# A change to a kernel

A Trainium2 kernel in raw Bass. Each change is traced through the code before it is run; then its result is given, and at the end why.

## The inputs

From the reference program:

~~~python
kernel_name = 'mk_early_fusion_d1_tok_img1024_r4_230333'
~~~

The reference program's inputs, by name, type and shape:

~~~text
x: float32 [64, 3, 96, 96]
txt: float32 [64, 32, 256]
L0_tok_W_lin: float32 [256, 768]
L0_tok_b_lin: float32 [256]
L0_tok_class_token: float32 [1, 1, 256]
L0_tok_position_embeddings: float32 [1, 37, 256]
L0_attn_W_dq: float32 [256, 64]
L0_attn_W_uq: float32 [64, 256]
L0_attn_q_ln_g: float32 [64]
L0_attn_q_ln_b: float32 [64]
L0_attn_W_dkv: float32 [256, 64]
L0_attn_W_ukv: float32 [64, 512]
L0_attn_kv_ln_g: float32 [64]
L0_attn_kv_ln_b: float32 [64]
L0_attn_W_o: float32 [256, 256]
L0_ffn_w12: float32 [8, 1024, 256]
L0_ffn_w3: float32 [8, 256, 512]
L0_ffn_gate_w: float32 [8, 256]
~~~

## The kernel

This version passes the check below. Parts that the changes do not touch are left out, as marked.

~~~python
import concourse.bass as bass
from concourse import mybir
from contextlib import ExitStack
P = 128
BATCH, IMG, TXT = 64, 36, 32
S = 1 + IMG + TXT
TOKENS = BATCH * S
TOKEN_TILES = -(-TOKENS // P)
PADDED = TOKEN_TILES * P
D = 256
F = 768
FK = F // P
DK = D // P
IMG_TOKENS = BATCH * IMG
PER_TILE = P // IMG
EMB = PER_TILE * IMG
IMG_TILES = -(-BATCH // PER_TILE)
HEADS, DH = 16, 16
PAIR = 2 * S
PAIRS = HEADS // 2
ROWS = 8
SLOTS = -(-S // ROWS)
KEYS = [3 * ROWS, 6 * ROWS, S]
OFFSETS = [3 * sum(KEYS[:k]) for k in range(3)]
WIDTH = 3 * sum(KEYS)
REACH = S + SLOTS * ROWS
PROJ = D // 4
E = 8
TOP = 2
HID = 512
HK = HID // P
TILES = (TOKENS * TOP - E) // P + E
# ... lines 33 to 36 left out
def build(nc, patches, txt, w_lin, b_lin, cls, pos, w_down, gamma, beta, w_uq, w_uk, w_uv, w_o, w12, w3, gate, out):
# ... lines 38 to 42 left out
    h_rows = nc.dram_tensor("h_rows", [PADDED, D], fp32, kind="Internal").ap()
    normed_rows = nc.dram_tensor("normed_rows", [PADDED, D], fp32, kind="Internal").ap()
    ctx = ExitStack()
    with ctx:
        def sem(name):
            return ctx.enter_context(nc.semaphore(name))
        def sb(stack, name, shape, dt=fp32):
            return stack.enter_context(nc.sbuf_tensor(name, shape, dt))
        def ps(stack, name, shape, dt=fp32):
            return stack.enter_context(nc.psum_tensor(name, shape, dt))
# ... lines 53 to 55 left out
        ident = sb(ctx, "ident", [P, P])
        consts_ready = sem("consts_ready")
        pads_cleared = sem("pads_cleared")
        until_gate(nc, sb, ps, sem, locals())
        route_and_experts(nc, ctx, sb, ps, sem, locals())
def until_gate(nc, sb, ps, sem, env):
    with ExitStack() as ctx:
# ... lines 63 to 70 stand in the diff
        zero_rows = sb(ctx, "zero_rows", [P, D])
        c_t = sb(ctx, "c_t", [P, PADDED])
        rows = sb(ctx, "rows", [P, TOKEN_TILES, D])
        o_t = sb(ctx, "o_t", [P, DK, PADDED])
        v_sb = [sb(ctx, f"v_sb{n}", [S, HEADS // 2, 4, DH]) for n in range(4)]
        p_t = [sb(ctx, f"p_t{n}", [S, SLOTS * P]) for n in range(2)]
        env = {**env, **locals()}
        embed(nc, sb, ps, sem, env)
        compress(nc, sb, ps, sem, env)
        attention(nc, sb, ps, sem, env)
        output(nc, sb, ps, sem, env)
def after(eng, semaphore, value):
    if not (isinstance(value, int) and value <= 0):
        eng.wait_ge(semaphore, value)
# ... lines 85 to 100 left out
def embed(nc, sb, ps, sem, env):
    ALU, ACT = env["ALU"], env["ACT"]
    patches, txt, h_rows, ident = (env[n] for n in ("patches", "txt", "h_rows", "ident"))
    w_down_sb, gamma_sb, beta_sb, absorbed, w_v, w_o_sb, gate_sb, minus_half, o_t, v_sb, p_t = (
        env[n] for n in ("w_down_sb", "gamma_sb", "beta_sb", "absorbed", "w_v", "w_o_sb",
                         "gate_sb", "minus_half", "o_t", "v_sb", "p_t"))
    consts_ready, zero_rows = env["consts_ready"], env["zero_rows"]
    by_batch = h_rows[0:TOKENS, :].rearrange("(b s) d -> b s d", s=S)
    with ExitStack() as ctx:
# ... lines 110 to 114 left out
        cls_sb = sb(ctx, "cls_sb", [BATCH, D])
        cls_pos_sb = sb(ctx, "cls_pos_sb", [BATCH, D])
        ps_emb = [ps(ctx, f"ps_emb{n}", [P, 512])[0:EMB, 0:D] for n in range(2)]
        patch_in = [sem(f"patch_in{n}") for n in range(3)]
        w_lin_in, small_in, base_in = sem("w_lin_in"), sem("small_in"), sem("base_in")
        emb_mm, emb_added = sem("emb_mm"), sem("emb_added")
# ... lines 121 to 130 stand in the diff
            return min(PER_TILE, BATCH - t * PER_TILE)
        @block.sync
        def _(sp):
            sp.dma_start(w_lin_sb[:, :, :], env["w_lin"].rearrange("(k p) d -> p k d", p=P)).then_inc(w_lin_in, 16)
            for t in range(IMG_TILES):
                n = batches(t) * IMG
                if t >= 3:
                    sp.wait_ge(emb_mm, t - 2)
                at = t * FK * EMB
                sp.dma_start(patch_sb[t % 3][:, 0:FK * n], patches[:, at:at + FK * n]).then_inc(patch_in[t % 3], 16)
                if t == 1:
                    sp.dma_start(w_down_sb[:, :, :],
# ... lines 143 to 150 stand in the diff
                                 env["gate"].rearrange("(k p) e -> p k e", p=P)).then_inc(small_in, 16)
# ... lines 152 to 158 stand in the diff
            pool.memset(ident[:, :], 0.0).then_inc(consts_ready, 1)
            pool.wait_ge(consts_ready, 3)
            pool.affine_select(out=ident[:, :], in_=ident[:, :], compare_op=ALU.not_equal, fill=1.0, base=0,
                               pattern=[[-1, P]], channel_multiplier=1).then_inc(consts_ready, 1)
            for n in range(4):
# ... lines 164 to 172 stand in the diff
        def _(act):
            act.dma_start(wq_heads[:, :, :], env["w_uq"]).then_inc(heads_in, 16)
            act.dma_start(wk_heads[:, :, :], env["w_uk"]).then_inc(heads_in, 16)
            act.dma_start(base_sb[:, :], env["b_lin"].to_broadcast([EMB, D])).then_inc(base_in, 16)
            for n in range(PER_TILE):
                act.dma_start(img_pos_sb[n * IMG:(n + 1) * IMG, :], env["pos"][1:1 + IMG, :]).then_inc(base_in, 16)
# ... lines 179 to 188 stand in the diff
                act.wait_ge(emb_added, t + 1)
                for n in range(batches(t)):
# ... lines 191 to 193 left out
            for n in range(2):
                act.wait_ge(emb_stored[n], 16 * sum(batches(t) for t in range(n, IMG_TILES, 2)))
# ... lines 196 to 207 left out
                                  ALU.add).then_inc(emb_added, 1)
        @block.tensor
# ... lines 210 to 219 stand in the diff
                pe.wait_ge(patch_in[t % 3], 16 * (t // 3 + 1))
                if t >= 2:
                    pe.wait_ge(emb_added, t - 1)
                for k in range(FK):
                    mm = pe.matmul(ps_emb[t % 2][0:n, :], patch_sb[t % 3][:, k * n:(k + 1) * n], w_lin_sb[:, k, :],
                                   start=(k == 0), stop=(k == FK - 1))
                mm.then_inc(emb_mm, 1)
def compress(nc, sb, ps, sem, env):
    ALU, ACT = env["ALU"], env["ACT"]
    h_rows, rows, ident, minus_half, w_down_sb, gamma_sb, beta_sb, c_t = (
        env[n] for n in ("h_rows", "rows", "ident", "minus_half", "w_down_sb", "gamma_sb", "beta_sb", "c_t"))
    with ExitStack() as ctx:
# ... lines 232 to 250 left out
        N = TOKEN_TILES
        HEAD, ALL = 7, N + 4
# ... lines 253 to 259 left out
        def _(sp):
            def body(s, quarter, active):
                par = quarter % 2
                if active(0):
                    if not isinstance(s, int) or s >= 2:
                        sp.wait_ge(loaded[par], parity_count(1, s - 2, par))
                    src = h_rows[s * P:(s + 1) * P, :] if isinstance(s, int) else h_rows[bass.ds(s * P, P), :]
                    sp.dma_start(row_of(rows, s), src).then_inc(loaded[par], 16)
# ... lines 268 to 297 left out
        def _(pe):
            def body(s, quarter, active):
                par = quarter % 2
                if active(2):
                    pe.wait_ge(xt_copied, s - 1)
                    after(pe, cn_ready, s - 5)
                    for k in range(DK):
                        mm = pe.matmul(ps_down[(quarter - 2) % 4], xn_t[par][:, k, :], w_down_sb[:, k, :], start=(k == 0),
                                       stop=(k == DK - 1))
                    mm.then_inc(down_done, 1)
                if active(4):
                    pe.wait_ge(cn_ready, s - 3)
                    after(pe, ct_copied, s - 5)
                    pe.transpose(ps_ct[par], cn[par][:, :], ident[:, :]).then_inc(ct_done, 1)
                if active(1):
                    pe.wait_ge(xn_ready, s)
                    after(pe, xt_copied, s - 2)
                    for k in range(DK):
                        mm = pe.transpose(ps_xt[1 - par][:, k, :], xn[1 - par][:, k * P:(k + 1) * P], ident[:, :])
                    mm.then_inc(xt_done, 1)
            run(pe, body)
        @block.vector
        def _(dve):
            def body(s, quarter, active):
# ... lines 322 to 326 left out
                if active(1):
                    dve.wait_ge(rstd1_done, s)
                    after(dve, xt_done, s - 2)
                    dve.tensor_scalar(xn[1 - par][:, :], row_of(rows, s - 1), mv1[1 - par][:, 0:1],
                                      rstd1[1 - par][:, 0:1], ALU.subtract, ALU.mult).then_inc(xn_ready, 1)
# ... lines 332 to 360 left out
def attention(nc, sb, ps, sem, env):
    ALU, ACT, AX = env["ALU"], env["ACT"], env["AX"]
    absorbed, w_v, c_t, o_t, v_sb, p_t, ident = (
# ... lines 364 to 370 stand in the diff
        lane_i = sb(ctx, "lane_i", [P, 2], env["i32"])
        lane = sb(ctx, "lane", [P, 3])
        masked = sb(ctx, "masked", [P, WIDTH])
        probs = [sb(ctx, f"probs{n}", [P, WIDTH]) for n in range(4)]
        row_max = sb(ctx, "row_max", [P, SLOTS])
        row_sum = sb(ctx, "row_sum", [P, SLOTS])
        inv_sum = [sb(ctx, f"inv_sum{n}", [P, SLOTS]) for n in range(2)]
# ... lines 378 to 385 stand in the diff
        v_done, v_copied = sem("v_done"), sem("v_copied")
        scores_done = sem("scores_done")
        zero_marked, masked_done, max_done, shifted, exp_done = (
            sem("zero_marked"), sem("masked_done"), sem("max_done"), sem("shifted"), sem("exp_done"))
# ... lines 390 to 396 stand in the diff
                body(s, s % 4, lambda k: 0 <= s - k < BATCH)
        def by_slot(tile, k):
            return tile[:, OFFSETS[k]:OFFSETS[k] + 3 * KEYS[k]].rearrange("p (j c) -> p j c", j=3)
        @block.sync
        def _(sp):
            out, zero_rows, pads_cleared = (env[n] for n in ("out", "zero_rows", "pads_cleared"))
            W3, early_in = env["W3"], sem("early_in")
# ... lines 404 to 411 stand in the diff
                                 env["w3"][e].rearrange("(c p) d -> p c d", p=P)).then_inc(early_in, 16)
                    sp.dma_start(env["W12"][0][:, e * 2 * HID:(e + 1) * 2 * HID],
                                 env["w12"][e, 0:P, :]).then_inc(early_in, 16)
            sp.wait_ge(early_in, 16 * E * 2)
            sp.dma_start(out[PADDED:OUT_ROWS, :], zero_rows[0:OUT_ROWS - PADDED, 0:D]).then_inc(pads_cleared, 16)
            sp.wait_ge(pads_cleared, 16)
        @block.gpsimd
        def _(pool):
# ... lines 420 to 423 left out
            def body(s, quarter, active):
                par = quarter % 2
                if active(3):
# ... lines 427 to 430 left out
                    for k in range(3):
                        last = pool.tensor_tensor(
                            by_slot(x, k), by_slot(x, k),
                            inv_sum[1 - par][:, 3 * k:3 * k + 3].unsqueeze(2).to_broadcast([P, 3, KEYS[k]]), ALU.mult)
                    last.then_inc(probs_ready, 1)
            run(pool, body)
        @block.scalar
        def _(act):
# ... lines 439 to 446 stand in the diff
                    for a in range(2):
                        last = act.activation(
                            g_sb[quarter // 2][:, a, :, h:h + 2, :].rearrange("p j h q -> p h j q"),
# ... lines 450 to 486 stand in the diff
            def body(s, quarter, active):
# ... lines 488 to 558 stand in the diff
        def _(dve):
            dve.wait_ge(ranks_made, 4)
# ... lines 561 to 570 left out
            def body(s, quarter, active):
                par = quarter % 2
                if active(2):
                    b, x = s - 2, probs[(quarter - 2) % 4]
                    dve.wait_ge(scores_done, b + 1)
                    dve.scalar_tensor_tensor(masked[:, :], ps_s[par][:, 0:WIDTH], 0.0, blocked[:, :], ALU.is_equal,
                                             ALU.max).then_inc(zero_marked, 1)
                if active(3):
                    b3, x3 = s - 3, probs[(quarter - 3) % 4]
                    dve.wait_ge(exp_done, b3 + 1)
                    for k in range(3):
                        last = dve.tensor_reduce(row_sum[:, 3 * k:3 * k + 3], by_slot(x3, k), AX.X, ALU.add)
# ... lines 583 to 589 stand in the diff
                    dve.wait_ge(sum_done, b3 + 1)
                    after(dve, probs_ready, s - 4)
# ... lines 592 to 604 left out
def output(nc, sb, ps, sem, env):
    ALU, ACT = env["ALU"], env["ACT"]
    normed_rows = env["normed_rows"]
    out, rows, scores_all, ident, minus_half, w_o_sb, gate_sb, o_t = (
        env[n] for n in ("out", "rows", "scores_all", "ident", "minus_half", "w_o_sb", "gate_sb", "o_t"))
    with ExitStack() as ctx:
# ... lines 611 to 628 left out
        N = TOKEN_TILES
        HEAD, ALL = 7, N + 4
# ... lines 631 to 637 left out
        def _(sp):
            def body(s, par, active):
                if active(1):
                    sp.wait_ge(h_out_ready, s)
                    b = s - 1
                    dst = out[b * P:(b + 1) * P, :] if isinstance(b, int) else out[bass.ds(b * P, P), :]
                    sp.dma_start(dst, h_out[1 - par][:, :]).then_inc(h_stored[1 - par], 16)
                if active(2):
                    sp.wait_ge(xn2_ready, s - 1)
                    b = s - 2
                    dst = normed_rows[b * P:(b + 1) * P, :] if isinstance(b, int) else normed_rows[bass.ds(b * P, P), :]
                    sp.dma_start(dst, xn2[par][:, :]).then_inc(xn2_stored[par], 16)
# ... lines 650 to 662 left out
        def _(act):
            def body(s, par, active):
                if active(0):
                    after(act, wo_done, s - 1)
                    src = o_t[:, :, s * P:(s + 1) * P] if isinstance(s, int) else o_t[:, :, bass.ds(s * P, P)]
                    act.activation(o_tile[par][:, :, :], src, ACT.Copy).then_inc(o_ready, 1)
                if active(3):
                    act.wait_ge(x2t_done, s - 2)
                    after(act, gate_done, s - 4)
                    act.activation(xn2_t[1 - par][:, :, :], ps_x2t[1 - par], ACT.Copy).then_inc(x2t_copied, 1)
            run(act, body)
        @block.tensor
        def _(pe):
            def body(s, par, active):
                if active(0):
                    pe.wait_ge(o_ready, s + 1)
                    after(pe, h_out_ready, s - 1)
                    for k in range(DK):
                        mm = pe.matmul(ps_wo[par], o_tile[par][:, k, :], w_o_sb[:, k, :], start=(k == 0),
                                       stop=(k == DK - 1))
                    mm.then_inc(wo_done, 1)
                if active(2):
                    pe.wait_ge(xn2_ready, s - 1)
                    after(pe, x2t_copied, s - 3)
                    for k in range(DK):
                        mm = pe.transpose(ps_x2t[par][:, k, :], xn2[par][:, k * P:(k + 1) * P], ident[:, :])
                    mm.then_inc(x2t_done, 1)
                if active(3):
                    pe.wait_ge(x2t_copied, s - 2)
                    after(pe, gate_copied, s - 4)
                    for k in range(DK):
                        mm = pe.matmul(ps_gate[1 - par], xn2_t[1 - par][:, k, :], gate_sb[:, k, :], start=(k == 0),
                                       stop=(k == DK - 1))
                    mm.then_inc(gate_done, 1)
            run(pe, body)
        @block.vector
        def _(dve):
            def body(s, par, active):
# ... lines 701 to 706 left out
                if active(2):
# ... lines 708 to 710 left out
                    dve.tensor_scalar(xn2[par][:, :], h_out[par][:, :], mv2[par][:, 0:1], rstd2[par][:, 0:1], ALU.subtract,
                                      ALU.mult).then_inc(xn2_ready, 1)
# ... lines 713 to 716 left out
                if active(4):
                    b = s - 4
                    dve.wait_ge(gate_done, b + 1)
                    dst = (scores_all[:, b, :] if isinstance(b, int)
                           else scores_all[:, bass.ds(b, 1), :].rearrange("p a e -> p (a e)"))
                    dve.tensor_copy(dst, ps_gate[par]).then_inc(gate_copied, 1)
# ... lines 723 to 727 left out
def route_and_experts(nc, outer, sb, ps, sem, env):
# ... lines 729 to 734 stand in the diff
        tie_rank = sb(ctx, "tie_rank", [P, E])
        before = sb(ctx, "before", [P, P])
        ones = sb(ctx, "ones", [P, P])
        iota_i = sb(ctx, "iota_i", [P, P], i32)
        token_i = sb(ctx, "token_i", [P, NT], i32)
        first = [sb(ctx, f"first{n}", [P, NT, E]) for n in range(TOP)]
        work = sb(ctx, "work", [P, NT, E])
# ... lines 742 to 745 left out
        both = sb(ctx, "both", [P, NT, E])
# ... lines 747 to 751 left out
        slot_f = sb(ctx, "slot_f", [P, TOP, NT])
        slot_i = sb(ctx, "slot_i", [P, TOP, NT], i32)
        tile_no = sb(ctx, "tile_no", [P, TILES])
        token_f = sb(ctx, "token_f", [P, NT])
        prob = sb(ctx, "prob", [P, TOP, NT])
        slot_tile_i = sb(ctx, "slot_tile_i", [P, TOP, NT], i32)
        slot_tile = sb(ctx, "slot_tile", [P, TOP, NT])
# ... lines 759 to 766 stand in the diff
        target_i = sb(ctx, "target_i", [P, TILES], i32)
        tile_expert = sb(ctx, "tile_expert", [1, TILES])
        tile_expert_i = sb(ctx, "tile_expert_i", [1, TILES], i32)
# ... lines 770 to 772 left out
        x_t = [sb(ctx, f"x_t{n}", [P, DK, P]) for n in range(2)]
# ... lines 774 to 784 left out
        ps_owner = ps_h[1][:, 0, 0:2 * TILES]
# ... lines 786 to 795 left out
        w_staged, gate_done = sem("w_staged"), sem("moe_gate_done")
# ... lines 797 to 810 stand in the diff
        block = ctx.enter_context(nc.Block())
        @block.gpsimd
        def _(pool):
            pool.iota(token_i[:, :], pattern=[[P, NT]], base=1, channel_multiplier=1).then_inc(made, 1)
            pool.iota(iota_i[:, 0:E], pattern=[[-1, E]], base=E, channel_multiplier=0).then_inc(made, 1)
            pool.iota(iota_i[:, E:E + TILES], pattern=[[1, TILES]], base=0, channel_multiplier=0).then_inc(made, 1)
# ... lines 817 to 819 left out
            pool.wait_ge(made, 6)
# ... lines 821 to 831 stand in the diff
                pool.indirect_dma_start(
                    out=x_in[par][:, :], out_offset=None, in_=normed_rows[:, :],
                    in_offset=bass.IndirectOffsetOnAxis(ap=source[par][:, 0:1], axis=0),
# ... lines 835 to 838 left out
            def body(s, par, active):
                if active(-AHEAD):
                    known = s + AHEAD + 1 if isinstance(s, int) else pool.to_reg(s + AHEAD + 1)
                    turned = s + 1 if isinstance(s, int) else pool.to_reg(s + 1)
                    pool.wait_ge(slots_ready, 1)
                    pool.wait_ge(source_known, known)
                    pool.wait_ge(xt_done, turned)
# ... lines 846 to 861 left out
            pool.wait_ge(y_added, 16 * TILES)
        @block.vector
        def _(dve):
# ... lines 865 to 878 left out
            scores = scores_all
            for n in range(TOP):
# ... lines 881 to 885 left out
                if n == 0:
                    link(dve.scalar_tensor_tensor(rest[:, :, :], first[0][:, :, :], MASKED, scores_all[:, :, :],
                                                  ALU.mult, ALU.add))
                    scores = rest
            link(dve.tensor_tensor(both[:, :, :], first[0][:, :, :], first[1][:, :, :], ALU.add))
            dve.memset(both[TOKENS - (NT - 1) * P:P, NT - 1, :], 0.0).then_inc(both_ready, 1)
# ... lines 892 to 912 left out
            for n in range(TOP):
                link(dve.tensor_tensor(work[:, :, :], work2[:, :, :], first[n][:, :, :], ALU.mult))
# ... lines 915 to 918 left out
            link(dve.tensor_copy(slot_tile[:, :, :], slot_tile_i[:, :, :]))
# ... lines 920 to 940 stand in the diff
            link(dve.tensor_scalar(pad_row[:, :], owner[:, :], 0.0, trash_row[:, 0:1], ALU.is_equal, ALU.mult))
# ... lines 942 to 944 left out
            def column(table, t):
                return table[:, t:t + 1] if isinstance(t, int) else table[:, bass.ds(t, 1)]
            for n in range(AHEAD):
                dve.tensor_copy(source[n][:, :], column(source_i, n)).then_inc(source_known, 1)
            def body(s, par, active):
# ... lines 950 to 952 left out
                if active(1):
# ... lines 954 to 957 left out
                    dve.tensor_tensor(hidden_t[1 - par][:, :, :].rearrange("p c t -> p (c t)"), gated[:, :],
                                      ps_h[1 - par][:, 1, :], ALU.mult).then_inc(hidden_ready, 1)
                if active(2):
# ... lines 961 to 967 left out
                    dve.tensor_scalar(y_sb[par][:, :], ps_y[par][:, 0:D], weight[par][:, 0:1], None,
                                      ALU.mult).then_inc(y_ready, 1)
            peeled = run_steps(dve, body, HEAD, END, TILES)
            for s in range(END, ALL):
                peeled(s, TILES)
        @block.scalar
        def _(act):
            for k in range(1, DK):
                for e in range(E):
                    act.dma_start(W12[k][:, e * 2 * HID:(e + 1) * 2 * HID],
# ... lines 978 to 983 stand in the diff
                    after(act, h_done, s - 1)
                    act.activation(x_t[par][:, :, :], ps_xt[:, :, :], ACT.Copy).then_inc(xt_copied, 1)
                if active(0):
                    expert = expert_of(act, s)
                    after(act, h_done, s - 1)
                    for k in range(DK):
                        last = act.activation(w_tile[par][:, k, :], W12[k][:, bass.ds(expert * (2 * HID), 2 * HID)], ACT.Copy)
# ... lines 991 to 998 left out
            for s in range(END, ALL):
                peeled(s, TILES)
        @block.tensor
        def _(pe):
            pe.wait_ge(both_ready, 1)
            pe.wait_ge(made, 7)
# ... lines 1005 to 1018 stand in the diff
                if active(2):
                    down_expert = expert_of(pe, s - 2)
                if active(0):
                    pe.wait_ge(x_loaded[par], 16 * (s // 2 + 1) if isinstance(s, int) else (s - par + 2) * 8)
                    after(pe, xt_copied, s)
                    for k in range(DK):
                        mm = pe.transpose(ps_xt[:, k, :], x_in[par][:, k * P:(k + 1) * P], ident[:, :])
                    mm.then_inc(xt_done, 1)
                if active(1):
# ... lines 1028 to 1031 left out
                    for half in range(2):
                        for c in range(HK):
                            for k in range(DK):
                                mm = pe.matmul(ps_h[1 - par][:, half, c * P:(c + 1) * P],
                                               w_tile[1 - par][:, k, half * HID + c * P:half * HID + (c + 1) * P],
                                               x_t[1 - par][:, k, :], start=(k == 0), stop=(k == DK - 1))
                        mm.then_inc(h_done if half else gate_done, 1)
                if active(2):
# ... lines 1040 to 1042 left out
                    for c in range(HK):
                        mm = pe.matmul(ps_y[par][:, 0:D], hidden_t[par][:, c, :],
                                       W3[:, bass.ds(down_expert * (HK * D) + c * D, D)],
                                       start=(c == 0), stop=(c == HK - 1))
                    mm.then_inc(y_done, 1)
# ... lines 1048 to 1089 left out
~~~

## The check

Each version is built for the chip and then run in the instruction-level simulator with its race detector on. The run must end, and the outputs must be finite and agree with the reference within bounds. A version can fail by a data race, a semaphore race, a deadlock, NaN or inf, wrong values, a read of memory that it has not written, or a refusal by the build. The simulator fills memory that was never written with NaN and refuses most reads of bytes that still belong to an earlier tile.

## Change 1, to the kernel above

~~~diff
--- before.py
+++ after.py
@@ -63,8 +63,8 @@
         w_down_sb = sb(ctx, "w_down_sb", [P, DK, P])
         gamma_sb = sb(ctx, "gamma_sb", [P, 1])
         beta_sb = sb(ctx, "beta_sb", [P, 1])
-        absorbed = sb(ctx, "absorbed", [P, PAIRS, P])
-        w_v = sb(ctx, "w_v", [P, D])
+        absorbed = sb(ctx, "absorbed", [P, PAIRS // 2, P])
+        w_v = sb(ctx, "w_v", [P, P])
         w_o_sb = sb(ctx, "w_o_sb", [P, DK, D])
         gate_sb = sb(ctx, "gate_sb", [P, DK, E])
         minus_half = sb(ctx, "minus_half", [P, 2])
@@ -121,10 +121,10 @@
         emb_stored = [sem(f"emb_stored{n}") for n in range(2)]
         base_ready, rows_laid, zeros_made = sem("base_ready"), sem("rows_laid"), sem("zeros_made")
         rows_padded = sem("rows_padded")
-        SMALL = 6
+        SMALL = 7
         wq_heads = sb(ctx, "wq_heads", [DH, HEADS, PROJ])
         wk_heads = sb(ctx, "wk_heads", [DH, HEADS, PROJ])
-        ps_absorbed = [ps(ctx, f"ps_absorbed{n}", [P, 512])[0:PROJ, :] for n in range(2)]
+        ps_absorbed = ps(ctx, "ps_absorbed", [P, 512])
         heads_in, absorbed_done, absorbed_copied = sem("heads_in"), sem("absorbed_done"), sem("absorbed_copied")
         block = ctx.enter_context(nc.Block())
         def batches(t):
@@ -143,8 +143,9 @@
                                  env["w_down"].rearrange("(k p) d -> p k d", p=P)).then_inc(small_in, 16)
                     sp.dma_start(gamma_sb[:, :], env["gamma"]).then_inc(small_in, 16)
                     sp.dma_start(beta_sb[:, :], env["beta"]).then_inc(small_in, 16)
-                    sp.wait_ge(zeros_made, 1)
-                    sp.dma_start(w_v[PROJ:P, :], env["w_uv"]).then_inc(small_in, 16)
+                    for k in range(2):
+                        sp.dma_start(w_v[k * PROJ:(k + 1) * PROJ, :],
+                                     env["w_uv"][:, k * P:(k + 1) * P]).then_inc(small_in, 16)
                     sp.dma_start(w_o_sb[:, :, :],
                                  env["w_o"].rearrange("(k p) d -> p k d", p=P)).then_inc(small_in, 16)
                     sp.dma_start(gate_sb[:, :, :],
@@ -152,7 +153,6 @@
             sp.wait_ge(small_in, 16 * SMALL)
         @block.gpsimd
         def _(pool):
-            pool.memset(w_v[0:PROJ, :], 0.0).then_inc(zeros_made, 1)
             pool.memset(zero_rows[:, :], 0.0).then_inc(zeros_made, 1)
             pool.memset(minus_half[:, :], -0.5).then_inc(consts_ready, 1)
             pool.memset(o_t[:, :, TOKENS:PADDED], 0.0).then_inc(consts_ready, 1)
@@ -164,9 +164,7 @@
                 pool.memset(v_sb[n][:, :, :, :], 0.0).then_inc(consts_ready, 1)
             for n in range(2):
                 pool.memset(p_t[n][:, :], 0.0).then_inc(consts_ready, 1)
-            pool.wait_ge(consts_ready, 10)
-            pool.memset(absorbed[PROJ:P, :, :], 0.0).then_inc(consts_ready, 1)
-            pool.wait_ge(zeros_made, 2)
+            pool.wait_ge(zeros_made, 1)
             pool.dma_start(h_rows[TOKENS:PADDED, :], zero_rows[0:PADDED - TOKENS, 0:D]).then_inc(rows_padded, 16)
             pool.wait_ge(rows_padded, 16)
         @block.scalar
@@ -179,10 +177,9 @@
             act.dma_start(cls_sb[:, :], env["cls"].to_broadcast([BATCH, D])).then_inc(base_in, 16)
             act.dma_start(cls_pos_sb[:, :], env["pos"][0:1, :].to_broadcast([BATCH, D])).then_inc(base_in, 16)
             act.dma_start(by_batch[:, 1 + IMG:S, :], txt.rearrange("(b t) d -> b t d", t=TXT)).then_inc(rows_laid, 16)
-            for n in range(2):
-                act.wait_ge(absorbed_done, n + 1)
-                act.activation(absorbed[0:PROJ, n * (PAIRS // 2):(n + 1) * (PAIRS // 2), :],
-                               ps_absorbed[n].rearrange("p (h d) -> p h d", d=P), ACT.Copy).then_inc(absorbed_copied, 1)
+            act.wait_ge(absorbed_done, 1)
+            act.activation(absorbed[:, :, :].rearrange("p h d -> p (h d)"), ps_absorbed[:, :],
+                           ACT.Copy).then_inc(absorbed_copied, 1)
             act.wait_ge(base_ready, 2)
             act.dma_start(by_batch[:, 0, :], cls_sb[:, :]).then_inc(rows_laid, 16)
             for t in range(IMG_TILES):
@@ -210,10 +207,11 @@
         def _(pe):
             pe.wait_ge(heads_in, 32)
             for h in range(HEADS):
-                mm = pe.matmul(ps_absorbed[h // PAIRS][:, (h % PAIRS) * PROJ:(h % PAIRS + 1) * PROJ], wq_heads[:, h, :],
-                               wk_heads[:, h, :], start=True, stop=True)
-                if h % PAIRS == PAIRS - 1:
-                    mm.then_inc(absorbed_done, 1)
+                pair, o = h // 2, h % 2
+                part = slice(pair // 2 % 2 * PROJ, (pair // 2 % 2 + 1) * PROJ)
+                at = (pair // 4 * 2 + pair % 2) * P + o * PROJ
+                mm = pe.matmul(ps_absorbed[part, at:at + PROJ], wq_heads[:, h, :], wk_heads[:, h, :], start=True, stop=True)
+            mm.then_inc(absorbed_done, 1)
             pe.wait_ge(w_lin_in, 16)
             for t in range(IMG_TILES):
                 n = batches(t) * IMG
@@ -364,7 +362,8 @@
         env[n] for n in ("absorbed", "w_v", "c_t", "o_t", "v_sb", "p_t", "ident"))
     with ExitStack() as ctx:
         CHUNK = 4
-        kv_low = sb(ctx, "kv_low", [PROJ, 4 * CHUNK * S])
+        SPAN = CHUNK * S + REACH - PAIR
+        c_swap = sb(ctx, "c_swap", [P, 4, SPAN])
         g_sb = [sb(ctx, f"g_sb{n}", [P, 2, SLOTS, PAIRS, ROWS]) for n in range(2)]
         blocked = sb(ctx, "blocked", [P, WIDTH])
         key_rank = sb(ctx, "key_rank", [P, WIDTH], env["i32"])
@@ -378,8 +377,9 @@
         ps_s = [ps(ctx, f"ps_s{n}", [P, 512]) for n in range(2)]
         ps_g = [ps(ctx, f"ps_g{n}", [P, 512])[:, 0:2 * REACH].rearrange("p (h t) -> p h t", h=2) for n in range(2)]
         ps_pt = [ps(ctx, f"ps_pt{n}", [P, 512]) for n in range(2)]
-        ps_v = ps(ctx, "ps_v", [P, 512])[0:S, 0:D]
-        ps_o = ps(ctx, "ps_o", [P, 512])[:, 0:DK * SLOTS * ROWS].rearrange("p (u q) -> p u q", u=DK)
+        ps_vo = ps(ctx, "ps_vo", [P, 2, 512])
+        ps_v = ps_vo[0:S, :, 0:P]
+        ps_o = ps_vo[:, 1, D:D + DK * SLOTS * ROWS].rearrange("p (u q) -> p u q", u=DK)
         keys_in = [sem(f"keys_in{n}") for n in range(4)]
         ranks_made, lanes_made, blocked_made = sem("ranks_made"), sem("lanes_made"), sem("blocked_made")
         g_done, g_copied = sem("g_done"), sem("g_copied")
@@ -390,7 +390,7 @@
         sum_done, inv_done, probs_ready = sem("sum_done"), sem("inv_done"), sem("probs_ready")
         pt_done, pt_copied = sem("pt_done"), sem("pt_copied")
         o_done, o_copied = sem("o_done"), sem("o_copied")
-        ALL = BATCH + 5
+        ALL = BATCH + 6
         block = ctx.enter_context(nc.Block())
         def run(eng, body):
             for s in range(ALL):
@@ -404,8 +404,9 @@
             for c in range(BATCH // CHUNK):
                 if c >= 4:
                     sp.wait_ge(scores_done, (c - 3) * CHUNK)
-                at = c % 4 * CHUNK * S
-                sp.dma_start(kv_low[:, at:at + CHUNK * S], c_t[PROJ:P, c * CHUNK * S:(c + 1) * CHUNK * S]).then_inc(keys_in[c % 4], 16)
+                for k in range(2):
+                    sp.dma_start(c_swap[k * PROJ:(k + 1) * PROJ, c % 4, :],
+                                 c_t[(1 - k) * PROJ:(2 - k) * PROJ, c * CHUNK * S:c * CHUNK * S + SPAN]).then_inc(keys_in[c % 4], 16)
                 if 3 <= c < 3 + E:
                     e = c - 3
                     sp.dma_start(W3[:, e * HK * D:(e + 1) * HK * D].rearrange("p (c d) -> p c d", c=HK),
@@ -439,8 +440,7 @@
             def body(s, quarter, active):
                 par = quarter % 2
                 def copy_projected(k):
-                    n = 2 * s + k
-                    act.wait_ge(g_done, n + 1)
+                    act.wait_ge(g_done, s + 1)
                     if k == 0 and par == 0:
                         after(act, scores_done, s - 2)
                     h = 4 * par + 2 * k
@@ -450,37 +450,35 @@
                             ps_g[k][:, :, a * S:a * S + SLOTS * ROWS].rearrange("p h (j q) -> p h j q", q=ROWS), ACT.Copy)
                     last.then_inc(g_copied, 1)
                 def copy_turned(k):
-                    n = (s - 4) * 3 + k
-                    act.wait_ge(pt_done, n + 1)
+                    b = s - 5
+                    act.wait_ge(pt_done, 3 * b + k + 1)
                     if k == 0:
-                        after(act, o_done, s - 5)
-                    bank = (par + k) % 2
-                    act.activation(p_t[par][0:KEYS[k], 3 * k * P:(3 * k + 3) * P], ps_pt[bank][0:KEYS[k], 0:3 * P],
-                                   ACT.Copy).then_inc(pt_copied, 1)
-                if active(4):
+                        after(act, o_done, b - 1)
+                    act.activation(p_t[b % 2][0:KEYS[k], 3 * k * P:(3 * k + 3) * P],
+                                   ps_pt[(b + k) % 2][0:KEYS[k], 0:3 * P], ACT.Copy).then_inc(pt_copied, 1)
+                if active(5):
                     copy_turned(0)
                     copy_turned(1)
                 if active(0):
                     copy_projected(0)
-                if active(4):
+                    copy_projected(1)
+                if active(2):
+                    b = s - 2
+                    act.wait_ge(v_done, b + 1)
+                    after(act, o_done, b - 3)
+                    act.activation(v_sb[b % 4][:, :, 0:4:3, :].rearrange("p (k g) i d -> p k g i d", k=2),
+                                   ps_v.rearrange("p k (g i d) -> p k g i d", i=2, d=DH), ACT.Copy).then_inc(v_copied, 1)
+                if active(5):
                     copy_turned(2)
-                if active(0):
-                    copy_projected(1)
-                if active(2):
-                    act.wait_ge(v_done, s - 1)
-                    after(act, o_done, s - 5)
-                    act.activation(v_sb[(quarter - 2) % 4][:, :, 0:4:3, :],
-                                   ps_v.rearrange("p (g i d) -> p g i d", i=2, d=DH), ACT.Copy).then_inc(v_copied, 1)
-                if active(2):
-                    b = s - 2
+                if active(3):
+                    b = s - 3
                     act.wait_ge(shifted, b + 1)
-                    x = probs[(quarter - 2) % 4]
+                    x = probs[b % 4]
                     act.activation(x[:, :], x[:, :], ACT.Exp, scale=float(DH) ** -0.5).then_inc(exp_done, 1)
-                if active(4):
-                    b = s - 4
+                if active(5):
+                    b = s - 5
                     act.wait_ge(o_done, b + 1)
-                    dst = o_t[:, :, b * S:(b + 1) * S] if isinstance(b, int) else o_t[:, :, bass.ds(b * S, S)]
-                    act.activation(dst, ps_o[:, :, 0:S], ACT.Copy).then_inc(o_copied, 1)
+                    act.activation(o_t[:, :, b * S:(b + 1) * S], ps_o[:, :, 0:S], ACT.Copy).then_inc(o_copied, 1)
             run(act, body)
         @block.tensor
         def _(pe):
@@ -488,71 +486,76 @@
                 par = quarter % 2
                 def scores():
                     b, buf = s - 2, (quarter - 2) % 4 // 2
-                    if b % CHUNK == 0:
-                        pe.wait_ge(keys_in[b // CHUNK % 4], 16 * (b // (4 * CHUNK) + 1))
-                    pe.wait_ge(g_copied, s * 2 - 2 if par else s * 2)
+                    pe.wait_ge(g_copied, s * 2 - 2 if b % 2 else s * 2)
                     after(pe, masked_done, b - 1)
                     for j in range(SLOTS):
                         k = j // 3
                         col = OFFSETS[k] + (j % 3) * KEYS[k]
                         for o in range(2):
                             half = slice(o * PROJ, (o + 1) * PROJ)
-                            at = b * S if o else b % (4 * CHUNK) * S
-                            keys = (c_t if o else kv_low)[half, at:at + KEYS[k]]
                             mm = pe.matmul(ps_s[par][half, col:col + KEYS[k]],
-                                           g_sb[buf][half, par, j, :, :].rearrange("p h q -> p (h q)"), keys,
-                                           start=True, stop=True)
+                                           g_sb[buf][half, par, j, :, :].rearrange("p h q -> p (h q)"),
+                                           keys_of(b, o, KEYS[k]), start=True, stop=True)
                     mm.then_inc(scores_done, 1)
-                def project(k):
+                def keys_of(b, o, width):
+                    if o:
+                        return c_t[PROJ:P, b * S:b * S + width]
+                    at = b % CHUNK * S
+                    return c_swap[0:PROJ, b // CHUNK % 4, at:at + width]
+                def project():
+                    if s % CHUNK == 0:
+                        pe.wait_ge(keys_in[s // CHUNK % 4], 32 * (s // (4 * CHUNK) + 1))
                     pair = s - par
-                    after(pe, g_copied, 2 * s + k - 1)
+                    at = pair % CHUNK * S
+                    after(pe, g_copied, 2 * s)
                     for h in range(2):
-                        mm = pe.matmul(ps_g[k][:, h, :], absorbed[:, 4 * par + 2 * k + h, :], c_t[:, pair * S:pair * S + REACH],
-                                       start=True, stop=True)
+                        pe.matmul(ps_g[0][:, h, :], absorbed[0:PROJ, 2 * par + h, :], c_t[0:PROJ, pair * S:pair * S + REACH],
+                                  start=True, stop=True)
+                        mm = pe.matmul(ps_g[1][:, h, :], absorbed[PROJ:P, 2 * par + h, :],
+                                       c_swap[PROJ:P, pair // CHUNK % 4, at:at + REACH], start=True, stop=True)
                     mm.then_inc(g_done, 1)
                 def values():
                     b = s - 2
                     after(pe, v_copied, b)
-                    pe.matmul(ps_v, c_t[:, b * S:(b + 1) * S], w_v[:, :], start=True,
-                              stop=True).then_inc(v_done, 1)
+                    for k in range(2):
+                        mm = pe.matmul(ps_v[:, k, :], keys_of(b, k, S), w_v[k * PROJ:(k + 1) * PROJ, :], start=True, stop=True)
+                    mm.then_inc(v_done, 1)
                 def turn(k):
-                    n = (s - 4) * 3 + k
+                    b = s - 5
                     if k == 0:
-                        pe.wait_ge(probs_ready, s - 3)
-                    after(pe, pt_copied, n - 1)
+                        pe.wait_ge(probs_ready, b + 1)
+                    after(pe, pt_copied, 3 * b + k - 1)
                     for j in range(3):
                         at = OFFSETS[k] + j * KEYS[k]
-                        mm = pe.transpose(ps_pt[(par + k) % 2][0:KEYS[k], j * P:(j + 1) * P],
-                                          probs[quarter % 4][:, at:at + KEYS[k]], ident[:, :])
+                        mm = pe.transpose(ps_pt[(b + k) % 2][0:KEYS[k], j * P:(j + 1) * P],
+                                          probs[b % 4][:, at:at + KEYS[k]], ident[:, :])
                     mm.then_inc(pt_done, 1)
                 def times_v():
-                    b = s - 4
+                    b = s - 5
                     pe.wait_ge(v_copied, b + 1)
                     pe.wait_ge(pt_copied, 3 * b + 3)
                     after(pe, o_copied, b)
-                    turned = p_t[par][:, :].rearrange("k (j c q) -> k j c q", j=SLOTS, q=ROWS)
+                    turned = p_t[b % 2][:, :].rearrange("k (j c q) -> k j c q", j=SLOTS, q=ROWS)
                     for u in range(DK):
                         for i in range(2):
                             for g in range(4):
                                 mm = pe.matmul(ps_o[32 * g:32 * g + 32, u, :],
-                                               v_sb[quarter % 4][:, 4 * u + g, 2 * i:2 * i + 2, :],
+                                               v_sb[b % 4][:, 4 * u + g, 2 * i:2 * i + 2, :],
                                                turned[:, :, PAIRS * i + 4 * u + g, :],
                                                start=(i == 0), stop=(i == 1))
                     mm.then_inc(o_done, 1)
-                if active(2):
-                    scores()
-                if active(4):
+                if active(5):
                     turn(0)
                     turn(1)
                 if active(0):
-                    project(0)
-                if active(4):
+                    project()
+                if active(2):
+                    values()
+                if active(5):
                     turn(2)
-                if active(0):
-                    project(1)
-                if active(2):
-                    values()
-                if active(4):
+                if active(2):
+                    scores()
+                if active(5):
                     times_v()
             run(pe, body)
         @block.vector
@@ -583,7 +586,7 @@
                     last.then_inc(sum_done, 1)
                 if active(2):
                     dve.wait_ge(zero_marked, b + 1)
-                    after(dve, pt_done, (s - 5) * 3)
+                    after(dve, pt_done, (b - 3) * 3)
                     dve.scalar_tensor_tensor(x[:, :], masked[:, :], MASKED, ps_s[par][:, 0:WIDTH], ALU.mult,
                                              ALU.add).then_inc(masked_done, 1)
                 if active(3):
@@ -729,6 +732,7 @@
     fp32, i32, ALU, ACT, AX = env["fp32"], env["i32"], env["ALU"], env["ACT"], env["AX"]
     out, normed_rows, scores_all, ident = (env[n] for n in ("out", "normed_rows", "scores_all", "ident"))
     NT = TOKEN_TILES
+    BUNCH = 7
     ctx = ExitStack()
     with ctx:
         W12 = [*env["W12"], sb(ctx, "W12_1", [P, E * 2 * HID])]
@@ -759,8 +763,9 @@
         slot_row = sb(ctx, "slot_row", [P, TOP, NT])
         place_i = sb(ctx, "place_i", [P, P], i32)
         place = sb(ctx, "place", [P, P])
-        at_row = [sb(ctx, f"at_row{n}", [P, P]) for n in range(4)]
-        at_tile = [sb(ctx, f"at_tile{n}", [P, 2, TILES]) for n in range(4)]
+        at_row = [sb(ctx, f"at_row{n}", [P, BUNCH, P]) for n in range(2)]
+        in_tile = [sb(ctx, f"in_tile{n}", [P, BUNCH, TILES]) for n in range(2)]
+        at_tile = [sb(ctx, f"at_tile{n}", [P, BUNCH, 2, TILES]) for n in range(2)]
         owner = sb(ctx, "owner", [P, TILES])
         owner_p = sb(ctx, "owner_p", [P, TILES])
         source_i = sb(ctx, "source_i", [P, TILES], i32)
@@ -797,14 +802,16 @@
         h_done, silu_done, hidden_ready = sem("h_done"), sem("silu_done"), sem("hidden_ready")
         y_done, y_ready = sem("y_done"), sem("y_ready")
         source_known, weight_known, dest_known = sem("source_known"), sem("weight_known"), sem("dest_known")
-        row_marked, tile_marked, prob_marked = sem("row_marked"), sem("tile_marked"), sem("prob_marked")
-        slots_split, entry_added = sem("slots_split"), sem("entry_added")
+        row_marked, tile_marked = sem("row_marked"), sem("tile_marked")
+        token_marked, prob_marked = sem("token_marked"), sem("prob_marked")
+        slots_split, bunch_added = sem("slots_split"), sem("bunch_added")
         y_added = sem("y_added")
         AHEAD = 2
         HEAD, END, ALL = 8, TILES - 4, TILES + 2
-        ENTRIES = [(t, n) for t in range(NT) for n in range(TOP)]
-        def by_pool(i):
-            return i % 4 != 0
+        BUNCHES = [(t, n) for t in range(0, NT, BUNCH) for n in range(TOP)]
+        def spread(table, g, width):
+            t, n = BUNCHES[g]
+            return table[:, n, t:t + BUNCH].unsqueeze(2).to_broadcast([P, BUNCH, width])
         def expert_of(eng, t):
             at = tile_expert_i[0:1, t:t + 1] if isinstance(t, int) else tile_expert_i[0:1, bass.ds(t, 1)]
             return eng.value_load(at, min_val=0, max_val=E - 1)
@@ -821,11 +828,12 @@
             pool.affine_select(out=before[:, :], in_=ones[:, :], compare_op=ALU.is_gt, fill=0.0, base=0,
                                pattern=[[1, P]], channel_multiplier=-1).then_inc(made, 1)
             pool.wait_ge(slots_split, 1)
-            for i, (b, n) in enumerate(ENTRIES):
-                if by_pool(i):
-                    after(pool, entry_added, i - 3)
-                    pool.tensor_scalar(at_tile[i % 4][:, 1, :], tile_no[:, :], slot_tile[:, n, b:b + 1],
-                                       prob[:, n, b:b + 1], ALU.is_equal, ALU.mult).then_inc(prob_marked, 1)
+            for g, (t, n) in enumerate(BUNCHES):
+                pool.wait_ge(tile_marked, g + 1)
+                after(pool, bunch_added, g - 1)
+                pool.tensor_tensor(at_tile[g % 2][:, :, 0, :], in_tile[g % 2][:, :, :],
+                                   token_f[:, t:t + BUNCH].unsqueeze(2).to_broadcast([P, BUNCH, TILES]),
+                                   ALU.mult).then_inc(token_marked, 1)
             last_row = pool.to_reg(OUT_ROWS - 1)
             last_token = pool.to_reg(PADDED - 1)
             def gather(par):
@@ -920,21 +928,22 @@
             dve.scalar_tensor_tensor(slot_row[:, :, :], slot_tile[:, :, :], -float(P), slot_f[:, :, :],
                                      ALU.mult, ALU.add).then_inc(slots_split, 1)
             dve.wait_ge(slots_split, 1)
-            for i, (b, n) in enumerate(ENTRIES):
-                after(dve, entry_added, i - 3)
-                dve.tensor_scalar(at_row[i % 4][:, :], place[:, :], slot_row[:, n, b:b + 1], None,
+            places = place[:, :].unsqueeze(1).to_broadcast([P, BUNCH, P])
+            tiles = tile_no[:, :].unsqueeze(1).to_broadcast([P, BUNCH, TILES])
+            for g in range(len(BUNCHES)):
+                after(dve, token_marked, g - 1)
+                after(dve, prob_marked, (g - 1) * BUNCH)
+                dve.tensor_tensor(in_tile[g % 2][:, :, :], tiles, spread(slot_tile, g, TILES),
+                                  ALU.is_equal).then_inc(tile_marked, 1)
+                after(dve, bunch_added, g - 1)
+                dve.tensor_tensor(at_row[g % 2][:, :, :], places, spread(slot_row, g, P),
                                   ALU.is_equal).then_inc(row_marked, 1)
-                if not by_pool(i):
-                    dve.tensor_scalar(at_tile[i % 4][:, 1, :], tile_no[:, :], slot_tile[:, n, b:b + 1],
-                                      prob[:, n, b:b + 1], ALU.is_equal, ALU.mult)
-                dve.tensor_scalar(at_tile[i % 4][:, 0, :], tile_no[:, :], slot_tile[:, n, b:b + 1], token_f[:, b:b + 1],
-                                  ALU.is_equal, ALU.mult).then_inc(tile_marked, 1)
             link(dve.tensor_scalar(tile_expert[:, :], tile_no[0:1, :], tile_start[0:1, 1:2], None, ALU.is_ge))
             for e in range(2, E):
                 link(dve.scalar_tensor_tensor(tile_expert[:, :], tile_no[0:1, :], tile_start[0:1, e:e + 1],
                                               tile_expert[:, :], ALU.is_ge, ALU.add))
             dve.tensor_copy(tile_expert_i[:, :], tile_expert[:, :]).then_inc(tile_expert_ready, 1)
-            dve.wait_ge(entry_added, len(ENTRIES))
+            dve.wait_ge(bunch_added, len(BUNCHES))
             link(dve.tensor_copy(owner[:, :], ps_owner[:, 0:TILES]))
             link(dve.tensor_copy(owner_p[:, :], ps_owner[:, TILES:2 * TILES]))
             link(dve.tensor_scalar(source_i[:, :], owner[:, :], -1.0, 0.0, ALU.add, ALU.max))
@@ -978,6 +987,12 @@
                                   env["w12"][e, k * P:(k + 1) * P, :]).then_inc(weights_in, 16)
             act.wait_ge(gap_ready, 1)
             act.activation(small[:, :], small[:, :], ACT.Exp).then_inc(gap_exp, 1)
+            for g, (t, n) in enumerate(BUNCHES):
+                act.wait_ge(tile_marked, g + 1)
+                after(act, bunch_added, g - 1)
+                for i in range(BUNCH):
+                    act.activation(at_tile[g % 2][:, i, 1, :], in_tile[g % 2][:, i, :], ACT.Copy,
+                                   scale=prob[:, n, t + i:t + i + 1]).then_inc(prob_marked, 1)
             def body(s, par, active):
                 if active(0):
                     act.wait_ge(xt_done, s + 1)
@@ -1005,14 +1020,16 @@
             choice = both[:, :, :].rearrange("p b e -> p (b e)")
             pe.matmul(ps_prefix, before[:, :], choice, start=True, stop=True)
             pe.matmul(ps_total, ones[:, :], choice, start=True, stop=True).then_inc(prefix_done, 1)
-            for i, (b, n) in enumerate(ENTRIES):
-                real = min(P, TOKENS - b * P)
-                pe.wait_ge(row_marked, i + 1)
-                pe.wait_ge(tile_marked, i + 1)
-                after(pe, prob_marked, sum(by_pool(j) for j in range(i + 1)))
-                pe.matmul(ps_owner, at_row[i % 4][0:real, :],
-                          at_tile[i % 4][0:real, :, :].rearrange("p a t -> p (a t)"),
-                          start=(i == 0), stop=(i == len(ENTRIES) - 1)).then_inc(entry_added, 1)
+            for g, (t, n) in enumerate(BUNCHES):
+                pe.wait_ge(row_marked, g + 1)
+                pe.wait_ge(token_marked, g + 1)
+                for i in range(BUNCH):
+                    real = min(P, TOKENS - (t + i) * P)
+                    pe.wait_ge(prob_marked, g * BUNCH + i + 1)
+                    mm = pe.matmul(ps_owner, at_row[g % 2][0:real, i, :],
+                                   at_tile[g % 2][0:real, i, :, :].rearrange("p a t -> p (a t)"),
+                                   start=(g == 0 and i == 0), stop=(g == len(BUNCHES) - 1 and i == BUNCH - 1))
+                mm.then_inc(bunch_added, 1)
             pe.wait_ge(slots_ready, 1)
             pe.wait_ge(tile_expert_ready, 1)
             def body(s, par, active):
~~~

### Trace

1. The hunks, in order.
 - `absorbed` becomes [128, 4, 128]; `w_v` becomes [128, 128].
 - In embed, `SMALL` is 7 and `ps_absorbed` is one bank. `w_uv` arrives in two halves, two Pool memsets and a `consts_ready` wait go, and the absorbed copy and its matmuls change.
 - In attention, `kv_low` becomes `c_swap`. `ps_v` and `ps_o` share a two-bank `ps_vo`, `ALL` grows by one, and the `keys_in`, ACT and PE bodies are reordered with the last stage at s-5. The DVE `pt_done` wait becomes `(b - 3) * 3`.
 - In routing, entries become bunches of 7, with `in_tile`, `token_marked` and `bunch_added`. Pool, DVE, ACT and PE each take part.

2. Constants: S = 69, TOKENS = 4416, 35 tiles, PADDED = 4480, SLOTS = 9, REACH = 141, SPAN = 276 + 141 - 138 = 279, TILES = 76. The last chunk reads c_t columns 4140 to 4419, inside 4480.

3. Embed. The small DMAs are w_down, gamma, beta, w_v twice, w_o and gate: 7, equal to `SMALL`. For pair 7, `at` = 3*128, and o = 1 ends at 512, one full bank. Pairs with `pair // 2 % 2` = 1 go to partitions 64 to 127. Reading `absorbed[0:PROJ, 2 * par + h]` gives pair 4*par+h, and the upper half gives 4*par+2+h, the same pairs that the two old values of k took. The removed zeros are no longer read: every contraction is now over 64 rows. Any other wait on `absorbed_copied` or on the total of `consts_ready` would lie in omitted lines.

4. Operand halves. `c_swap[0:64]` holds c_t's upper half, and `c_swap[64:128]` its lower half. Scores use upper-half data on either row half, as before. `project` uses lower-half data on both: c_t for bank `ps_g[0]`, c_swap for `ps_g[1]`. The two row tiles write different banks. In `values` the two row tiles write bank 0 and bank 1 of `ps_vo`, again different banks.

5. Can a c_swap slot be overwritten early? Chunk 4 waits `scores_done` >= 4, so batches 0 to 3 are scored. `values` and `project` for them precede those scores on PE, and MATMULs complete in program order. Chunk 15 waits 48, so chunk 11 is finished. PE waits 32 at s = 0 and 64 at s = 16, both DMAs of each fill. The next fill of a slot follows that wait, so increments of two fills do not mix.

6. PSUM total in attention: `ps_s` 2, `ps_g` 2, `ps_pt` 2, `ps_vo` 2, eight banks. Bank 1 of `ps_vo` holds `ps_v[:, 1, :]` in columns 0 to 127 and `ps_o` in columns 256 to 399. This sharing is new, so its users need ordering by bank.

7. First pairing: ACT's v copy against `times_v`. At s = 10, ACT copies v of batch 8 and then turn 2 of batch 5. PE's `times_v` waits `pt_copied` >= 18, which is that later copy. ACT is strict FIFO and the v copy precedes it, so the pairing is ordered. Steps 2 to 4 have no `times_v`.

8. Second pairing: ACT's copy from `ps_o` against the next `values`. At s = 9 the last ACT instruction copies `ps_o` for batch 4, after `o_done` >= 5. PE's step 10 then runs turn(0), turn(1), project, values. What do its waits show?
 - turn(0): `probs_ready` >= 6 and `pt_copied` >= 14.
 - turn(1): `pt_copied` >= 15, the turn-2 copy of ACT step 9, issued before the `ps_o` copy.
 - project: `g_copied` >= 20, also earlier in ACT step 9.
 - values: `v_copied` >= 8, the v copy of step 9, earlier too.

9. Is there an indirect path? `probs_ready` 6 concerns batch 5, whose exp was issued in ACT step 8, before the copy in question. `keys_in` goes back only to `scores_done`. The first wait that covers the `ps_o` copy is turn(2)'s `pt_copied` >= 16, a copy of ACT step 10. However, turn(2) stands after `values`. The `o_copied` wait sits in `times_v`, later still.

10. So `ps_v[:, 1, :]`, partitions 0 to 68 of bank 1, is written by PE with no order against ACT's read of `ps_o` on all 128 partitions of that bank. The columns are disjoint. The Trainium skill's PSUM page says a TensorE write and a ScalarE read on one bank and quadrant collide even at disjoint columns, and asks for guards by bank. The pair first arises at s = 6 (batch 0's `ps_o` copy in ACT step 5 against values of batch 4) and recurs through s = 65. In time, six transposes and project lie between, so a real overlap is not certain; only the missing order is.

11. Accumulation bits: `values` with start=True clears bank 1 bits only between complete `times_v` groups, since PE runs them in order. No partial sum is lost.

12. Other attention waits. `probs[b % 4]` is rewritten after `pt_done` >= 3(b-3), so batch b-4 is turned. `v_sb` waits `o_done` >= b-3, `p_t` waits b-1, and `ps_pt` banks alternate strictly over (b+k)%2. Scores for even b wait 2s g copies, for odd b 2s-2; at s = 65 that is 128, the total. Exp in ACT step s waits for DVE work of step s-1, and PE's next scores need masks of an earlier step, so no cycle appears. The v copy has four free dims and reads two banks, which the skill allows on this chip.

13. Routing. 35 = 5*7, so there are 10 bunches. `in_tile` is reused after `token_marked` >= g-1 and `prob_marked` >= 7(g-1); `at_row` and `at_tile` after `bunch_added` >= g-1. PE waits for all three writers. Only tile 34 has `real` = 64, and the accumulation starts once and stops once. The scale operand [P, 1] is legal on ACT. How `token_f` is made lies in omitted lines. New tiles take 7168 + 4256 + 8512 bytes against 4480 before; the full total cannot be formed here.

14. Values, counts and slot reuse trace cleanly. The remaining fault is the unordered PE write and ACT read in bank 1 of `ps_vo`, met in attention from s = 6. The forecast is a PSUM bank race; the doubt is whether disjoint columns with a gap in time are reported.

Verdict before the run: it fails with a data race (chance of passing: 40 in 100).

### Result

The version failed with a data race.

~~~text
PsumBankConflict: PSUM bank conflict (core 0): Activation READ(ps_vo) and the earlier PE WRITE(ps_vo) both use PSUM bank 7, partitions 0-31, and nothing orders them: the earlier instruction is PE instruction #464 and engine Activation is only synchronized with PE instructions through #452.
Prior Instruction I-3551 :  PE Matmult out=[dt.float32@ps_vo_set+512:[[1024, 69], [1, 128]]] in=[dt.float32@w_v_set+8192:[[128, 64], [1, 128]], dt.float32@c_t_set+286996:[[4480, 64], [1, 69]]] start_tensor_calc=True stop_tensor_calc=True tile_size=(64, 128) tile_position=(64, 0)  update:S[v_done]++1
Current Instruction I-2138 : ACT Activation wait:S[o_done]>=1 out=[dt.float32@o_t_set:[[8960, 128], [4480, 2], [1, 69]]] in=[dt.float32@ps_vo_set+768:[[1024, 128], [72, 2], [1, 69]], 0, 1, 0] func=ActivationFunctionType.Copy  update:S[o_copied]++1
~~~

## Trying a fix

Step 10 found it. PE #464 is the `k` = 1 matmul of `values` for batch 4 (286996 = 64*4480 + 4*69), twelve instructions past #452, which ends batch 0's `times_v`; ACT's `o_done` >= 1 read of `ps_o` shares bank 7. `values` needs an `o_copied` wait.

~~~diff
--- before.py
+++ after.py
@@ -518,4 +518,5 @@
                     b = s - 2
                     after(pe, v_copied, b)
+                    after(pe, o_copied, b - 3)
                     for k in range(2):
                         mm = pe.matmul(ps_v[:, k, :], keys_of(b, k, S), w_v[k * PROJ:(k + 1) * PROJ, :], start=True, stop=True)
~~~

In PE step s, b - 3 equals s - 5, so `values` follows the `ps_o` copy of batch s - 6, the last that `times_v` filled. At s = 6 the count is 1. That copy ends ACT step s - 1 and needs nothing from PE step s, so no cycle appears. No space is added. The opposite order already holds through `pt_copied`. The untested bunches and left-out lines remain the main risk. Chance of passing: 86 in 100.

The patched version passed the check.

The passing run confirms that the missing order was the `o_copied` wait; the patched version was not run on a chip. The patch cures the fault, since it waits for exactly the last O copy pending on the bank, and keeps all of the change. It gives up the overlap of `values` with that copy. Calling `values` after `turn(2)`, whose `pt_copied` wait covers the same copy, would also do by the code; not run.

## Why change 1 failed

The deciding rule, in the message and on the Trainium skill's PSUM page, is ordering by bank and quadrant, disjoint columns included. Before the change `ps_v` and `ps_o` were separate PSUM tensors, one bank each, so a wait kept per result was enough. By that page a chip would be harmed (error, wrong reads) whenever the two accesses overlap in time; whether they do was not tried on a chip.

The trace in hindsight. The forecast was right, and steps 8 to 10 decided it. Step 2 is false by one: "columns 4140 to 4419" should end at 4418, since 4140 + 279 is the exclusive end; the access stays in bounds. Step 7's ordering through ACT's strict FIFO was left as it stood, and the patched version passed without a further wait there. Step 12's exp ordering and step 13's `token_f` rest partly on left-out lines. The result settles step 14's doubt: an unordered pair on disjoint columns is reported. The message gives no times, so it does not show a gap; it lists the PE write as the earlier of the two.

To carry over. When a change packs two PSUM results into one bank, check each access to either result, read or write, against every access by another engine to the other result in the same quadrants, since waits kept per result no longer cover the bank.
